# A change to a kernel

A Trainium2 kernel in raw Bass. Each change is traced through the code before it is run; then its result is given, and at the end why.

## The inputs

From the reference program:

~~~python
kernel_name = 'mk_metaformer_d1_conv_nhwc768_r2_ca2980'
~~~

The reference program's inputs, by name, type and shape:

~~~text
x: float32 [1, 48, 48, 384]
L0_conv_qkv_w: float32 [384, 1152]
L0_conv_qkv_b: float32 [1152]
L0_conv_proj_w: float32 [384, 384]
L0_conv_proj_b: float32 [384]
L0_conv_rel_pos_h: float32 [95, 32]
L0_conv_rel_pos_w: float32 [95, 32]
L0_ffn_Wg: float32 [384, 8]
L0_ffn_bg: float32 [8]
L0_ffn_W1: float32 [8, 384, 1536]
L0_ffn_b1: float32 [8, 1536]
L0_ffn_W2: float32 [8, 1536, 384]
L0_ffn_b2: float32 [8, 384]
~~~

## The kernel

This version passes the check below. Parts that the changes do not touch are left out, as marked.

~~~python
from contextlib import ExitStack
import concourse.bass as bass
from concourse import mybir
F32 = mybir.dt.float32
F32R = mybir.dt.float32r
ACT = mybir.ActivationFunctionType
ALU = mybir.AluOpType
AX = mybir.AxisListType
P = 128
SIDE = 48
S = SIDE * SIDE
C = 384
KC = C // P
HEADS = 12
HD = C // HEADS
TILES = S // P
TB = 384
BLOCKS = S // TB
TPB = TB // P
QK_TILES = 2 * KC
HPT = P // HD
# ... lines 22 to 26 left out
def phase_qkv(nc, x, qkv_w, qkv_b, qkv_b_t, qk_hi_d, qk_lo_d, v_d):
    GT = 6
    LN_STEPS = 7
    with ExitStack() as ctx:
        def sb(name, shape, dt=F32):
            return ctx.enter_context(nc.sbuf_tensor(name, shape, dt))
        def sem(name):
            return ctx.enter_context(nc.semaphore(name))
        x_sb = sb("x_sb", [P, TILES, C])
        xn = [sb(f"xn{i}", [P, TPB, C]) for i in range(2)]
        stats = [sb(f"stats{i}", [P, TPB, 6]) for i in range(2)]
# ... lines 38 to 53 left out
        v_sb = sb("v_sb", [P, HEADS, TILES, VW], F32R)
        ps_t = ctx.enter_context(nc.psum_tensor("ps_t", [P, KC, 512], F32))
        ps_y = ctx.enter_context(nc.psum_tensor("ps_y", [P, 3, 512], F32))
# ... lines 57 to 78 left out
        block = ctx.enter_context(nc.Block())
        x_v = x.rearrange("(t p) c -> p t c", p=P)
        qk_hi_v = qk_hi_d.rearrange("(m p) n -> p m n", p=P)
        qk_lo_v = qk_lo_d.rearrange("(m p) n -> p m n", p=P)
# ... lines 83 to 108 left out
        def _(pool):
            for par in range(2):
                pool.sem_inc(st_out[par], 48)
# ... lines 112 to 159 left out
        def _(dve):
# ... lines 161 to 165 left out
            def measured(blk, par):
                for t in range(TPB):
                    last = dve.bn_stats(stats[par][:, t, :], row(blk, t))
                step(last, blk, 1)
                dve.sem_inc(aggr_go, 1)
                for t in range(TPB):
                    last = dve.bn_aggr(mv[par][:, t, :], stats[par][:, t, :])
# ... lines 173 to 211 left out
            dve.sem_inc(vf_ok, TPB)
# ... lines 213 to 244 left out
                    if m < 3:
                        pe.wait_ge(vf_ok, TPB * blk + m + 1)
                    else:
                        pe.wait_ge(lo_ok, OPB * blk + m - 2)
                    cut = slice(m * P, (m + 1) * P)
                    for n, (w, v) in enumerate([(w_hi, hi), (w_hi, lo), (w_lo, hi)]):
                        for k in range(KC):
                            last = pe.matmul(ps_y[:, m % 3, 0:TB], w[:, k, cut], v[:, k, :],
                                             start=(n + k == 0), stop=(n == 2 and k == KC - 1))
                    last.then_inc(y_ok, 1)
                if not last_block:
                    transposed(blk + 1, 1 - par)
                for t in range(TPB):
                    pe.wait_ge(lo_ok, OPB * blk + t + 4)
                    cut = slice(t * P, (t + 1) * P)
                    for n, (v, w) in enumerate([(hi, w_hi), (hi, w_lo), (lo, w_hi)]):
                        for k in range(KC):
                            last = pe.matmul(ps_y[:, t, 0:TB], v[:, k, cut], w[:, k, 2 * C:3 * C],
                                             start=(n + k == 0), stop=(n == 2 and k == KC - 1))
                    last.then_inc(y_ok, 1)
            pe.wait_ge(ident_ok, 2)
            transposed(0, 0)
            pe.wait_ge(w_lo_ok, 1)
            pe.wait_ge(wv_lo_ok, 1)
            for i in range(0, BLOCKS // 2 - 1):
                for par in range(2):
                    projected(2 * i + par, par)
            projected(BLOCKS - 2, 0)
            projected(BLOCKS - 1, 1, last_block=True)
QB = 2 * TB
QBLOCKS = S // QB
VARIANTS = TILES // 3
VROWS = SIDE // VARIANTS
OALL_HEADS = HEADS - 2
EARLY = 2 * HPT
LATE = HEADS - 1 - EARLY
FIRST_TILE = 27
SPLITS_AT = [11, 14]
WEIGHTS_AT = [1, 2]
SCALES_AT = [11, 12, 13, 14, 15, 16, 21, 22, 23]
SPLIT_EARLY = 2
TOP = 2 * HD + SIDE + VROWS + 1
UNITS = QBLOCKS * TILES
LEAD = 3
LOW_LEAD = 2
POOL_EVERY = 3
SHIFT = 12
RING = 4
def one_hots(pool, key_hi, key_rest, hot, done):
    made = 0
    half = SIDE // 2
    column, row, each = [[0, half], [-1, SIDE]], [[-1, half], [0, SIDE]], [[0, half], [0, SIDE]]
    row_mod = [[0, VARIANTS // 2], [-1, VROWS], [0, SIDE]]
    for keys, rows, fills in ((key_hi, P, lambda y: [(-HD, column), (-(HD + SIDE) - y, row)]),
                              (key_rest, TOP, lambda y: [(-2 * HD, column), (-(2 * HD + SIDE), row_mod), (-(TOP - 1), each)])):
        for y in (0, half):
            pool.memset(hot, 0.0).then_inc(done, 1)
            made += 1
            steps = fills(y)
            for n, (base, pattern) in enumerate(steps):
                src = hot[0:rows, :]
                dst = keys[:, y * SIDE:(y + half) * SIDE] if n == len(steps) - 1 else src
                def shaped(v):
                    return (v.rearrange("p (y x) -> p y x", x=SIDE) if len(pattern) == 2 else
                            v.rearrange("p (v y x) -> p v y x", y=VROWS, x=SIDE))
                pool.wait_ge(done, made)
                pool.affine_select(out=shaped(dst), in_=shaped(src), compare_op=ALU.not_equal, fill=1.0, base=base,
                                   pattern=pattern, channel_multiplier=1).then_inc(done, 1)
# ... lines 313 to 319 stand in the diff
        def sem(name):
            return ctx.enter_context(nc.semaphore(name))
        K3 = 3 * HD
        NQ = HPT * SIDE
        CPB = 4
        RINGS = 4
        WIDE = 256
        FILLS = 2 * SIDE // CPB
        GROUPS = HEADS // HPT
        Q_PARTS = 4
        OUTS = (32 * HPT, 64 * HPT)
        ORDER = (1, 0)
        tab_raw = sb("tab_raw", [K3, 2, REL])
        tab_hi = sb("tab_hi", [K3, 2, REL], F32R)
        tab = sb("tab", [K3, 2, REL], F32R)
        hot = sb("hot0", [P, S // 2])
        neg_lo = sb("neg_lo", [P, 1])
        LOW_AT = 64
        q_sb = [sb(f"q_sb{i}", [K3, HPT, S], F32R) for i in range(2)]
        out_both = [room[0:LOW_AT + SIDE, :, :].bitcast(F32R), sb("out_both", [LOW_AT + SIDE, HPT, S], F32R)[:]]
        out_hi = [o[0:SIDE] for o in out_both]
        out_lo = [o[LOW_AT:LOW_AT + SIDE] for o in out_both]
        ps = ctx.enter_context(nc.psum_tensor("ps", [P, RINGS, CPB, WIDE], F32))
        tab_in = sem("tab_in")
        mask_ok = sem("mask_ok")
        hot_ok = sem("hot_ok2")
        tab_hi_ok = sem("tab_hi_ok")
        tab_ok = sem("tab_ok")
        q_in = [[sem(f"q_in{n}_{i}") for i in range(Q_PARTS)] for n in range(2)]
        q_twice = sem("q_twice")
# ... lines 350 to 356 stand in the diff
            for r in range(3):
                sp.dma_start(tab_raw[r * HD:(r + 1) * HD, :, :], rel_t.rearrange("a d n -> d a n")).then_inc(tab_in, 16)
            def load_q(g):
                if g >= 2:
                    sp.wait_ge(ps_ok, FILLS * (g - 1) + 1)
                for part in range(Q_PARTS):
                    cols = slice(part * S // Q_PARTS, (part + 1) * S // Q_PARTS)
                    for r, src in ((0, qk_hi_d), (2, qk_lo_d)):
                        sp.dma_start(q_sb[g % 2][r * HD:(r + 1) * HD, :, cols].bitcast(F32),
                                     src[g * P:(g + 1) * P, cols].rearrange("(h d) n -> d h n", d=HD)).then_inc(q_in[g % 2][part], 16)
# ... lines 367 to 372 stand in the diff
                    for h in range(HPT):
                        for o, d in ((out_hi, rel_hi_d), (out_lo, rel_lo_d)):
# ... lines 375 to 382 stand in the diff
                pool.sem_inc(r_out[a], OUTS[a])
            pool.sem_inc(ps_ok, 1)
            pool.memset(neg_lo[:], 0.0).then_inc(mask_ok, 1)
            pool.wait_ge(mask_ok, 1)
            pool.memset(neg_lo[HD:2 * HD, :], -1.0).then_inc(mask_ok, 1)
            pool.wait_ge(mask_ok, 2)
            def twice(g):
                for part in range(Q_PARTS):
                    cols = slice(part * S // Q_PARTS, (part + 1) * S // Q_PARTS)
                    pool.wait_ge(q_in[g % 2][part], 32 * (g // 2) + 32)
                    pool.tensor_copy(q_sb[g % 2][HD:2 * HD, :, cols], q_sb[g % 2][0:HD, :, cols].bitcast(F32)).then_inc(q_twice, 1)
            twice(0)
            twice(1)
            pool.wait_ge(q_twice, 2 * Q_PARTS)
            one_hots(pool, key_hi, key_rest, hot[:], hot_ok)
            twice(2)
        @block.tensor
        def _(pe):
            pe.wait_ge(tab_ok, 1)
            for g in range(0, GROUPS):
                for f in range(FILLS):
                    a, ring = ORDER[f // (FILLS // 2)], f % RINGS
                    if a == 1 and f * CPB % (SIDE // Q_PARTS) == 0:
                        part = f * CPB // (SIDE // Q_PARTS)
                        pe.wait_ge(q_in[g % 2][part], 32 * (g // 2) + 32)
                        pe.wait_ge(q_twice, Q_PARTS * g + part + 1)
                    pe.wait_ge(r_lo, FILLS * g + f + 1)
                    for n in range(CPB):
                        c = (f * CPB + n) % SIDE
                        own = slice(c, S, SIDE) if a == 0 else slice(c * SIDE, (c + 1) * SIDE)
                        last = pe.matmul(ps[0:SIDE, ring, n, 0:NQ],
                                         tab[:, a, SIDE - 1 - c:REL - c], q_sb[g % 2][:, :, own], start=True, stop=True)
                    last.then_inc(ps_ok, 1)
        def places(o, f):
            c = f * CPB % SIDE
            v = o.rearrange("r h (y x) -> r h y x", x=SIDE)
            if ORDER[f // (FILLS // 2)] == 0:
                return v[:, :, :, c:c + CPB]
            return v[:, :, c:c + CPB, :].rearrange("r h c x -> r c h x")
        def results(f):
            v = ps[0:SIDE, f % RINGS, :, 0:NQ].rearrange("r c (h y) -> r c h y", h=HPT)
            return v.rearrange("r c h y -> r h y c") if ORDER[f // (FILLS // 2)] == 0 else v
        @block.scalar
        def _(act):
            act.wait_ge(tab_in, 48)
            act.copy(tab_hi[:], tab_raw[:]).then_inc(tab_hi_ok, 1)
            for g in range(0, GROUPS):
                for f in range(FILLS):
                    a = ORDER[f // (FILLS // 2)]
                    if f % (FILLS // 2) == 0:
                        act.wait_ge(r_out[a], OUTS[a] * (g + 1))
                    act.wait_ge(ps_ok, FILLS * g + f + 2)
                    act.copy(places(out_hi[a], f), results(f)).then_inc(r_hi, 1)
        @block.vector
        def _(dve):
            dve.sem_inc(r_lo, RINGS)
            dve.wait_ge(mask_ok, 2)
            dve.wait_ge(tab_hi_ok, 1)
            dve.scalar_tensor_tensor(tab[:], tab_hi[:].bitcast(F32), neg_lo[0:K3, :], tab_raw[:], ALU.mult, ALU.add).then_inc(tab_ok, 1)
            for g in range(0, GROUPS):
                for f in range(FILLS):
                    a = ORDER[f // (FILLS // 2)]
                    dve.wait_ge(r_hi, FILLS * g + f + 1)
# ... lines 446 to 458 stand in the diff
        val = [sb(f"val{i}", [P, TILES, VW], F32R) for i in range(2)]
        p_hi = [sb(f"p_hi{i}", [P, 2, TB], F32R) for i in range(RING)]
        p_lo = [sb(f"p_lo{i}", [P, 2, TB], F32R) for i in range(RING)]
        p_both = sb("p_f", [P, 2, 2, TB])
        p_f = [p_both[:, i, :, :] for i in range(2)]
        hot = p_both[:].rearrange("p i c n -> p (i c n)")[:, 0:S // 2]
        ident = sb("ident2", [P, P])
        mx = [sb(f"mx{i}", [P, 6, 6]) for i in range(QBLOCKS)]
        neg_m = [sb(f"neg_m{i}", [P, 6]) for i in range(QBLOCKS)]
        neg_mt = [sb(f"neg_mt{i}", [6, P], F32R) for i in range(QBLOCKS)]
        o_t = [nc.alloc_sbuf_tensor_at(f"o_t{i}", [VW, 2, TB], F32, offset=OT_AT + i * 2 * TB * 4) for i in range(2)]
        ot_hi, ot_lo = [nc.alloc_sbuf_tensor_at(n, [VW, 2, TB], F32R, offset=OT_AT + i * 2 * TB * 4) for i, n in enumerate(("ot_hi", "ot_lo"))]
        w_hi = sb("pw_hi", [P, KC, C], F32R)
        w_lo = sb("pw_lo", [P, KC, C], F32R)
        own_w_hi = sb("own_w_hi", [VW, C + 2], F32R)
        own_w_lo = sb("own_w_lo", [VW, C + 2], F32R)
        flat_early = sb("flat_early", [P, EARLY * S // P])
        flat_late = sb("flat_late", [P, LATE * S // P])
        rec = sb("rec", [P, TILES])
        freed = val[0][:].rearrange("p t w -> p (t w)")
        part_hi = [freed[:, i * C:(i + 1) * C].rearrange("p (k n) -> p k n", k=KC) for i in range(3)]
        part_hi.append(sb("part_hi", [P, KC, P], F32R)[:])
        raw = nc.alloc_sbuf_tensor_at("raw_weights", [P, KC * C + C + 2], F32, offset=ROOM_AT + KC * S * 4)
        raw_w = raw[:, 0:KC * C].rearrange("p (k n) -> p k n", k=KC)
        raw_own = raw[0:VW, KC * C:KC * C + C + 2]
        share = nc.alloc_sbuf_tensor_at("share", [P, KC, S], F32, offset=RING_AT)
        lows = nc.alloc_sbuf_tensor_at("lows", [P, KC, S], F32R, offset=ROOM_AT)
        ps_s = ctx.enter_context(nc.psum_tensor("ps_s", [P, 4, 512], F32))
        ps_m = ctx.enter_context(nc.psum_tensor("ps_m", [P, 2, 512], F32))
        ps_o = ctx.enter_context(nc.psum_tensor("ps_o", [P, 2, 512], F32))
        ident_ok = sem("ident_ok")
        hi_in = [sem(f"hi_in{i}") for i in range(2)]
        kv_in = [sem(f"kv_in{i}") for i in range(2)]
        rest_in = [sem(f"rest_in{i}") for i in range(QBLOCKS)]
        m_out = sem("m_out")
        hot_ok = sem("hot_ok")
        s_ok = sem("s_ok")
        hi_ok = sem("p_hi_ok")
        f_ok = sem("f_ok")
        lo_dve = sem("p_lo_dve")
        lo_pool = sem("p_lo_pool")
        pv_ok = sem("pv_ok")
        mm_ok = sem("mm_ok")
        mx_ok = sem("mx_ok")
        neg_ok = sem("neg_ok")
        turned = sem("turned2")
        negt_ok = sem("negt_ok")
        acc_a = sem("acc_a")
        acc_d = sem("acc_d")
        high_out = [sem(f"high_out{i}") for i in range(2)]
        ot_out = [sem(f"ot_out{i}") for i in range(2)]
        low_out = [sem(f"low_out{i}") for i in range(2)]
        raw_zero = sem("raw_zero")
        raw_in = sem("raw_in")
        w_split = sem("w_split")
        w_low = sem("w_low")
        sums_in = sem("sums_in")
        rec_ok = sem("rec_ok")
        rec_out = sem("rec_out")
        early_in = sem("early_in")
        late_in = sem("late_in")
        spread_in = [sem(f"spread_in{c}") for c in range(KC)]
        scaled = sem("scaled")
        x_in = [sem(f"x_in2_{b}") for b in range(QBLOCKS)]
        part_ok = sem("part_ok")
        low_ok = sem("low_ok")
        tail_mm = sem("tail_mm")
        evicted = sem("evicted")
        rec_made = sem("rec_made")
        block = ctx.enter_context(nc.Block())
        loop_heads = OALL_HEADS
        ACC = QBLOCKS * (HEADS - 1) + 1
        TPQ = TILES // QBLOCKS
# ... lines 532 to 556 left out
        def _(sp):
            def load_hi(h, par):
                rows = bass.ds(h * HD, HD)
                krows = bass.ds(C + h * HD, HD)
                sp.dma_start(key_hi[par][0:HD, :].bitcast(F32), qk_hi_d[krows, :]).then_inc(hi_in[par], 16)
                sp.dma_start(query_hi[par][0:HD, :].bitcast(F32), qk_hi_d[rows, :]).then_inc(hi_in[par], 16)
                sp.dma_start(query_hi[par][HD:P, :].bitcast(F32), rel_hi_d[bass.ds(h, 1), :, :].rearrange("a r n -> (a r) n")).then_inc(hi_in[par], 16)
            def load_kv(h, par):
                krows = bass.ds(C + h * HD, HD)
                sp.dma_start(key_rest[par][0:HD, :].bitcast(F32), qk_hi_d[krows, :]).then_inc(kv_in[par], 16)
                sp.dma_start(key_rest[par][HD:2 * HD, :].bitcast(F32), qk_lo_d[krows, :]).then_inc(kv_in[par], 16)
                sp.dma_start(val[par][:].bitcast(F32).rearrange("p t w -> p (t w)"), v_d[bass.ds(h, 1), :, :].rearrange("a p n -> (a p) n")).then_inc(kv_in[par], 16)
            def load_rest(h, b):
                rows = bass.ds(h * HD, HD)
                dst = query_rest[b]
                cols = slice(b * QB, (b + 1) * QB)
                def shared(src):
                    return src.rearrange("r (a n) -> r a n", a=1).broadcast_to([src.shape[0], VARIANTS, QB])
                rel = rel_lo_d[bass.ds(h, 1), :, cols].rearrange("a r n -> (a r) n")
                sp.dma_start(dst[0:HD, :, :].bitcast(F32), shared(qk_lo_d[rows, cols])).then_inc(rest_in[b], 16)
                sp.dma_start(dst[HD:2 * HD, :, :].bitcast(F32), shared(qk_hi_d[rows, cols])).then_inc(rest_in[b], 16)
                sp.dma_start(dst[2 * HD:2 * HD + SIDE, :, :].bitcast(F32), shared(rel[0:SIDE, :])).then_inc(rest_in[b], 16)
                sp.dma_start(dst[2 * HD + SIDE:TOP - 1, :, :].bitcast(F32),
                             rel[SIDE:2 * SIDE, :].rearrange("(v r) n -> r v n", r=VROWS)).then_inc(rest_in[b], 16)
            def load_max(h, b):
                row = m_d[bass.ds(h, 1), b * QB:(b + 1) * QB]
                sp.wait_ge(negt_ok, QBLOCKS * h + b + 1)
                sp.dma_start(row.rearrange("a (t p) -> (a t) p", p=P), neg_mt[b][:].bitcast(F32)).then_inc(m_out, 16)
                sp.wait_ge(m_out, 16 * (QBLOCKS * h + b + 1))
                sp.dma_start(query_rest[b][TOP - 1:TOP, :, :].bitcast(F32),
                             row.rearrange("r (a n) -> r a n", a=1).broadcast_to([1, VARIANTS, QB])).then_inc(rest_in[b], 16)
            def store(h, par, b):
                g = (QBLOCKS * par + b) % 2
                sp.wait_ge(acc_a, QBLOCKS * h + b + 2)
                sp.wait_ge(acc_d, QBLOCKS * h + b + 2)
                sp.dma_start(o_d[bass.ds(h * HD, HD), b * QB:(b + 1) * QB], o_t[g][0:HD, :, :].rearrange("r c n -> r (c n)")).then_inc(high_out[g], 16)
                sp.dma_start(sums_d[bass.ds(h, 1), b * QB:(b + 1) * QB],
                             o_t[g][VW - 1:VW, :, :].rearrange("r c n -> r (c n)")).then_inc(ot_out[g], 16)
            def load_weights():
                sp.wait_ge(raw_zero, 3)
                sp.dma_start(raw_w[:, 0:KC - 1, :], proj_w[0:(KC - 1) * P, :].rearrange("(k p) n -> p k n", p=P)).then_inc(raw_in, 16)
                sp.dma_start(raw_w[0:P - HD, KC - 1, :], proj_w[(KC - 1) * P:C - HD, :]).then_inc(raw_in, 16)
                sp.dma_start(raw_w[P - HD:P - HD + 1, KC - 1, :], proj_b.rearrange("(a n) -> a n", a=1)).then_inc(raw_in, 16)
                for r in range(2):
                    sp.dma_start(raw_own[r * HD:(r + 1) * HD, 0:C], proj_w[C - HD:C, :]).then_inc(raw_in, 16)
            def flat(d, first, heads):
                return d[first:first + heads, :].rearrange("h n -> (h n)").rearrange("(p n) -> p n", p=P)
            def load_x(g):
                rows = slice(g * TPQ, (g + 1) * TPQ)
                sp.wait_ge(scaled, QBLOCKS * (g + 1))
                sp.dma_start(x1[:, rows, :], x.rearrange("(t p) c -> p t c", p=P)[:, rows, :]).then_inc(x_in[g], 16)
            def joins(n):
                for g in range(2):
                    sp.wait_ge(ot_out[g], 16 * ((n + 1 - g) // 2))
                    sp.wait_ge(low_out[g], 16 * ((n + 1 - g) // 2))
            def spread(c, heads):
                for h in range(heads):
                    row = rec_d[c * HPT + h:c * HPT + h + 1, :].broadcast_to([HD, S])
                    sp.dma_start(share[h * HD:(h + 1) * HD, c, :], row).then_inc(spread_in[c], 16)
            def rest(h, par):
                sp.wait_ge(pv_ok, UNITS * h + RING)
                load_kv(h + 1, 1 - par)
                for b in range(QBLOCKS):
                    if b == QBLOCKS - 1 and h < HEADS - 2:
                        sp.wait_ge(s_ok, UNITS * (h + 1))
                        load_hi(h + 2, par)
                    store(h, par, b)
                    if h == HEADS - 2 and b == 0:
                        joins(QBLOCKS * EARLY)
                        sp.dma_start(flat_early[:], flat(sums_d, 0, EARLY)).then_inc(sums_in, 16)
                    sp.wait_ge(s_ok, UNITS * h + TILES * (b + 1))
                    load_rest(h + 1, b)
                    if h == HEADS - 2 and b == 0:
                        for c in range(2):
                            sp.dma_start(room[:, c, :], o_d[c * P:(c + 1) * P, :]).then_inc(early_in, 16)
                    if h == HEADS - 2 and b == 1:
                        sp.wait_ge(rec_ok, 1)
                        sp.dma_start(flat(rec_d, 0, EARLY), flat_early[:]).then_inc(rec_out, 16)
                    if b < 2:
                        load_max(h + 1, b)
                if h == HEADS - 2:
                    sp.wait_ge(s_ok, UNITS * (h + 1))
                    sp.wait_ge(rec_out, 16)
                    for c in range(2):
                        spread(c, HPT)
                    joins(QBLOCKS * (HEADS - 1))
                    sp.dma_start(flat_late[:], flat(sums_d, EARLY, LATE)).then_inc(sums_in, 16)
                    sp.wait_ge(raw_zero, 5)
                    sp.dma_start(room[0:P - HD, 2, :], o_d[2 * P:C - HD, :]).then_inc(late_in, 16)
                    sp.wait_ge(rec_ok, 2)
                    sp.dma_start(flat(rec_d, EARLY, LATE), flat_late[:]).then_inc(rec_out, 16)
                    sp.wait_ge(rec_out, 32)
                    spread(2, LATE)
                load_max(h + 1, 2)
                if h == HEADS - 4:
                    load_weights()
# ... lines 653 to 664 stand in the diff
            load_max(0, 2)
            for h in range(loop_heads):
                rest(h, h % 2)
            rest(HEADS - 2, 0)
        @block.gpsimd
        def _(pool):
            pool.memset(ident[:], 0.0).then_inc(ident_ok, 1)
            pool.wait_ge(ident_ok, 1)
            pool.affine_select(out=ident[:], in_=ident[:], compare_op=ALU.not_equal, fill=1.0, base=0,
                               pattern=[[-1, P]], channel_multiplier=1).then_inc(ident_ok, 1)
            one_hots(pool, key_hi[1], key_rest[1], hot, hot_ok)
            def joined(n):
                h, b = n // QBLOCKS, n % QBLOCKS
                g = n % 2
                pool.wait_ge(high_out[g], 16 * (n // 2) + 16)
                pool.dma_start(o_d[h * HD:(h + 1) * HD, b * QB:(b + 1) * QB], o_t[g][HD:2 * HD, :, :].rearrange("r c n -> r (c n)"),
                               accum_op=ALU.add).then_inc(low_out[g], 16)
            FIRST = 3 * POOL_EVERY
            JOIN = 8
            pool.memset(raw_w[P - HD:P, KC - 1, :], 0.0).then_inc(raw_zero, 1)
            pool.memset(raw_own, 0.0).then_inc(raw_zero, 1)
            pool.wait_ge(raw_zero, 2)
            pool.memset(raw_own[VW - 1:VW, C:C + 2], 1.0).then_inc(raw_zero, 1)
            pool.wait_ge(raw_zero, 3)
            pool.memset(room[P - HD:P, 2, :], 0.0).then_inc(raw_zero, 1)
            pool.wait_ge(raw_zero, 4)
            pool.memset(room[P - HD:P - HD + 1, 2, :], 1.0).then_inc(raw_zero, 1)
            pool.wait_ge(raw_zero, 5)
            def split_weights(n):
                if n == 0:
                    pool.wait_ge(raw_in, 80)
                pool.tensor_copy((w_hi[:], own_w_hi[:])[n], (raw_w, raw_own)[n]).then_inc(w_split, 1)
            def high_part(t):
                if t % TPQ == 0:
                    pool.wait_ge(scaled, 7 + t // TPQ)
                if t >= len(part_hi):
                    pool.wait_ge(tail_mm, number_of["all", t - len(part_hi)] + 1)
                pool.tensor_copy(part_hi[t % len(part_hi)], room[:, 0:KC, t * P:(t + 1) * P]).then_inc(part_ok, 1)
            def head(h, par, last=False):
                for idx in range(FIRST - 1, UNITS + FIRST - 1, POOL_EVERY):
                    if idx < UNITS:
                        low(pool, UNITS * h + idx, par, idx)
                    elif not last:
                        low(pool, UNITS * h + idx, 1 - par, idx - UNITS)
                    n = QBLOCKS * h + idx // TILES - 1
                    if idx % TILES == JOIN and idx < UNITS and 0 <= n < QBLOCKS * (HEADS - 1):
                        joined(n)
                    if h == HEADS - 2:
                        if idx in SPLITS_AT:
                            split_weights(SPLITS_AT.index(idx))
                    if last:
                        for t in range(TILES):
                            if idx <= unit_of["all", t] - 2 < idx + POOL_EVERY:
                                high_part(t)
            for idx in range(POOL_EVERY - 1, FIRST - 1, POOL_EVERY):
                low(pool, idx, 0, idx)
            for h in range(loop_heads):
                head(h, h % 2)
            head(HEADS - 2, 0)
            head(HEADS - 1, 1, last=True)
        @block.tensor
        def _(pe):
            def half(tp, s, c, ps):
                tile = slice(s // 3 * P, (s // 3 + 1) * P)
                keys = slice(s % 3 * QB + c * TB, s % 3 * QB + (c + 1) * TB)
                pe.matmul(ps[:, c, 0:TB], query_hi[tp][:, tile], key_hi[tp][:, keys], start=True, stop=True).then_inc(mm_ok, 1)
            def scores(n, par, idx, turn=None):
                b, j = idx // TILES, idx % TILES
                bank = 2 * (idx % 2)
                pe.wait_ge(f_ok, n + 1)
                if turn is not None:
                    pe.transpose(ps_s[0:6, bank, TB:TB + P], neg_m[turn][:], ident[:])
                for c in range(2):
                    pe.matmul(ps_s[:, bank + c, 0:TB], key_hi[par][:, j * P:(j + 1) * P],
                              query_hi[par][:, b * QB + c * TB:b * QB + (c + 1) * TB], start=True, stop=False)
                for c in range(2):
                    last = pe.matmul(ps_s[:, bank + c, 0:TB], key_rest[par][:, j * P:(j + 1) * P],
                                     query_rest[b][:, j // 3, c * TB:(c + 1) * TB], start=False, stop=True)
                last.then_inc(s_ok, 1)
            def pv(h, par, idx):
                j, r = idx % TILES, (2 * par + idx) % RING
                pe.wait_ge(*lo_done(h, idx))
                for part in (p_hi, p_lo):
                    for c in range(2):
                        last = pe.matmul(ps_o[0:VW, c, 0:TB], val[par][:, j, :], part[r][:, c, :],
                                         start=(j == 0 and part is p_hi), stop=(j == TILES - 1 and part is p_lo))
                last.then_inc(pv_ok, 1)
            def tail(kind, t):
                n = number_of[kind, t]
                if n == 0:
                    pe.wait_ge(mx_ok, 2 * UNITS * HEADS)
# ... lines 756 to 771 left out
            def head(h, par, last=False):
                for k in range(UNITS):
# ... lines 774 to 776 left out
                    if not (last and up != par):
# ... lines 778 to 782 left out
                        if turn is not None:
                            pe.wait_ge(neg_ok, QBLOCKS * (h + (turn < 2)) + turn + 1)
# ... lines 785 to 788 left out
                    if maxima:
                        if s == 0:
                            pe.wait_ge(hi_in[tp], 48 * ((h + 1) // 2 + 1))
# ... lines 792 to 797 left out
                    if k % TILES == 0:
                        made = QBLOCKS * h + (k // TILES if not last else 2 * (k // TILES)) + 1
# ... lines 800 to 810 left out
            pe.wait_ge(hi_in[0], 48)
# ... lines 812 to 831 left out
            head(HEADS - 2, 0)
            head(HEADS - 1, 1, last=True)
        @block.scalar
        def _(act):
# ... lines 836 to 846 left out
            def head(h, par, last=False):
                for k in range(UNITS):
                    if k % TILES == TILES - 1:
                        b = k // TILES
                        g = (QBLOCKS * par + b) % 2
                        act.wait_ge(pv_ok, UNITS * h + k + 1 + RING)
                        if last:
                            if b == 0:
                                for i in range(2):
                                    act.wait_ge(ot_out[i], 16 * ((QBLOCKS * h + 1 - i) // 2))
                                    act.wait_ge(low_out[i], 16 * ((QBLOCKS * h + 1 - i) // 2))
# ... lines 858 to 861 left out
                        else:
                            if QBLOCKS * h + b >= 2:
                                act.wait_ge(ot_out[g], 16 * ((QBLOCKS * h + b) // 2))
                                act.wait_ge(low_out[g], 16 * ((QBLOCKS * h + b) // 2))
# ... lines 866 to 869 left out
            act.sem_inc(acc_a, 1)
            act.sem_inc(f_ok, 2)
# ... lines 872 to 874 left out
            act.wait_ge(hot_ok, HOT_STEPS)
# ... lines 876 to 879 left out
            head(HEADS - 2, 0)
            head(HEADS - 1, 1, last=True)
        @block.vector
        def _(dve):
# ... lines 884 to 900 left out
            def scale(n):
                c, cols = n // QBLOCKS, slice(n % QBLOCKS * QB, (n % QBLOCKS + 1) * QB)
# ... lines 903 to 907 left out
                if n % QBLOCKS == 0:
                    dve.wait_ge(spread_in[c], 16 * (HPT if c < 2 else LATE))
                dve.tensor_tensor(room[0:rows, c, cols], room[0:rows, c, cols], share[0:rows, c, cols], ALU.mult).then_inc(scaled, 1)
            def low_part(t):
                dve.wait_ge(part_ok, t + 1)
                piece = room[:, 0:KC, t * P:(t + 1) * P]
                dve.tensor_tensor(lows[:, :, t * P:(t + 1) * P], piece, part_hi[t % len(part_hi)].bitcast(F32), ALU.subtract).then_inc(low_ok, 1)
            def added(kind, t):
                n = number_of[kind, t]
                if kind == "all":
# ... lines 918 to 920 left out
                    dve.tensor_tensor(x1[:, t, :], ps_m[:, n % 2, 0:C], x1[:, t, :], ALU.add).then_inc(evicted, 1)
                else:
# ... lines 923 to 926 left out
                    dve.scalar_tensor_tensor(x1[:, t, :], ps_m[:, n % 2, 0:C], rec[:, t:t + 1], x1[:, t, :], ALU.mult, ALU.add).then_inc(evicted, 1)
                    if t > 0:
                        measured(t - 1)
            def measured(t):
                dve.wait_ge(evicted, number_of["own", t] + 1)
                dve.bn_stats(stats[:, t, :], x1[:, t, :])
            def head(h, par, last=False):
                for k in range(UNITS):
                    if k % TILES == TILES - 1:
                        b = k // TILES
                        g = (QBLOCKS * par + b) % 2
# ... lines 938 to 943 left out
                        else:
                            if QBLOCKS * h + b >= 2:
                                dve.wait_ge(ot_out[g], 16 * ((QBLOCKS * h + b) // 2))
                                dve.wait_ge(low_out[g], 16 * ((QBLOCKS * h + b) // 2))
                            dve.tensor_copy(o_t[g][:, 1, :], ps_o[0:VW, 1, 0:TB]).then_inc(acc_d, 1)
                    if h == HEADS - 2 and k == TILES + 8:
# ... lines 950 to 981 left out
            dve.sem_inc(acc_d, 1)
            dve.sem_inc(pv_ok, RING)
# ... lines 984 to 990 left out
            head(HEADS - 2, 0)
            head(HEADS - 1, 1, last=True)
# ... lines 993 to 1007 left out
PERSIST_AT = ROOM_AT + HPT * S * 4
RING_AT = 81888
HALF = 4 * CHUNKS * PIECE
STATS_AT = RING_AT - 448
# ... lines 1012 to 1028 left out
class Sparse:
    def __init__(self, nc, ctx, w1_u, b1_t, w2_u, b2, out, x1, stats):
        def sem(name):
            return ctx.enter_context(nc.semaphore(name))
        sb = Place(nc, PERSIST_AT, RING_AT)
# ... lines 1034 to 1048 left out
        self.stats = stats
        self.ring = nc.alloc_sbuf_tensor_at("w_ring", [P, 2 * HALF], F32R, offset=RING_AT)
        self.x1 = x1
# ... lines 1052 to 1072 left out
def phase_gates(nc, gate_w, gate_b, xn_d, moe):
    with ExitStack() as ctx:
        def sem(name):
            return ctx.enter_context(nc.semaphore(name))
        x1, stats, ident = moe.x1, moe.stats, moe.ident
# ... lines 1078 to 1086 left out
        sb = Place(nc, WORK_AT, FIRST_AT)
# ... lines 1088 to 1094 left out
        before = sb("before", [P, P], F32R)
# ... lines 1096 to 1140 left out
        ps_t = [ctx.enter_context(nc.psum_tensor(f"ps_t{i}", [P, KC, 512], F32)) for i in range(2)]
        ps_g = ctx.enter_context(nc.psum_tensor("ps_g", [P, 2, 512], F32))
# ... lines 1143 to 1166 left out
        block = ctx.enter_context(nc.Block())
        @block.sync
        def _(sp):
# ... lines 1170 to 1182 left out
            for blk in range(BLOCKS):
                tiles = slice(blk * TPB, (blk + 1) * TPB)
                sp.dma_start(moe.out.rearrange("(t p) c -> p t c", p=P)[:, tiles, :], x1[:, tiles, :]).then_inc(moe.x1_out, 16)
# ... lines 1186 to 1290 left out
        def _(dve):
# ... lines 1292 to 1296 left out
            dve.sem_inc(lt_ok, 2)
            for t in range(TILES):
                last = dve.bn_aggr(mv[:, t, :], stats[:, t, :])
# ... lines 1300 to 1307 left out
            def normalised(blk, par):
                for t in range(TPB):
                    tile = bass.ds(TPB * blk + t, 1)
                    last = dve.tensor_scalar(xn[par][:, t, :], x1[:, tile, :].rearrange("p a c -> p (a c)"),
# ... lines 1312 to 1412 left out
def phase_experts(nc, xn_d, moe):
# ... lines 1414 to 1416 left out
    with ExitStack() as ctx:
        def sem(name):
            return ctx.enter_context(nc.semaphore(name))
        sb = Place(nc, ROOM_AT, PERSIST_AT)
# ... lines 1421 to 1432 left out
        ps_z = ctx.enter_context(nc.psum_tensor("ps_z", [P, 2, 512], F32))
        ps_h = ctx.enter_context(nc.psum_tensor("ps_h", [P, 2, FB, P], F32))
        ps_o = ctx.enter_context(nc.psum_tensor("ps_o3", [P, 2, 512], F32))
        ps_x = ctx.enter_context(nc.psum_tensor("ps_x", [P, 512], F32))
# ... lines 1437 to 1450 left out
        block = ctx.enter_context(nc.Block())
# ... lines 1452 to 1573 left out
                needs(act, t_ok, u - 1)
                act.copy(z_sb[u % 2][:].rearrange("p b n -> p (b n)"), ps_z[:, u % 2, :]).then_inc(zc_ok, 1)
            def gelus(u):
                s, c = u // CHUNKS, u % CHUNKS
                if c == 0:
                    at_bias[s] = act.value_load(moe.at_bias[0:1, s:s + 1], min_val=0, max_val=FF // P * (EXPERTS - 1))
                act.wait_ge(t_ok, u + 1)
                needs(act, hlo_ok, u - 1)
                for b in range(FB):
                    bias = moe.b1_sb[:, bass.ds(at_bias[s] + (c * FB + b), 1)]
                    last = act.activation(h_f[u % 2][:, b, :], ps_h[:, u % 2, b, :], ACT.Gelu, bias=bias)
                last.then_inc(hf_ok, 1)
            def h_high(u):
                act.wait_ge(hf_ok, u + 1)
                needs(act, y_ok, u - H_RING + 1)
                act.copy(h_hi[u % H_RING][:], h_f[u % 2][:]).then_inc(hhi_ok, 1)
            def y_out(s):
                act.wait_ge(y_ok, CHUNKS * s + CHUNKS)
                needs(act, sc_out, 16 * (s - 1))
                act.activation(y_sb[s % 2][:], ps_o[:, s % 2, 0:C], ACT.Copy, scale=moe.gate_s[:, s:s + 1]).then_inc(ye_ok, 1)
            x_out(0)
            for u in range(UNITS_F + 2):
                if u < UNITS_F:
                    z_out(u)
                if 1 <= u <= UNITS_F:
                    gelus(u - 1)
                if u % CHUNKS == 0 and u // CHUNKS + 1 < SLOTS:
                    x_out(u // CHUNKS + 1)
                if 1 <= u <= UNITS_F:
                    h_high(u - 1)
                if u % CHUNKS == 1 and u >= CHUNKS:
                    y_out(u // CHUNKS - 1)
        @block.vector
        def _(dve):
            for part in range(SPLIT_EARLY, PIECES):
                moe.split_piece(dve, part)
            for e in range(1, EXPERTS):
                if e == 1:
                    dve.wait_ge(moe.x1_out, 16 * BLOCKS)
                else:
                    end = dve.value_load(moe.ends[0:1, e - 2:e - 1], min_val=1, max_val=CHUNKS * SLOTS)
                for part in range(PIECES):
                    if e > 1:
                        dve.wait_ge(y_ok if part % 2 else z_ok, end + part // 2)
                    moe.split_piece(dve, e * PIECES + part)
def program(nc, x, qkv_w, qkv_b, qkv_b_t, proj_w, proj_b, rel_t, gate_w, gate_b, w1_u, b1_t, w2_u, b2, out):
    def dram(name, shape):
        return nc.dram_tensor(name, shape, F32).ap()
    nc.disable_value_cache = True
    qk_hi_d = dram("qk_hi_d", [2 * C, S])
    qk_lo_d = dram("qk_lo_d", [2 * C, S])
    v_d = dram("v_d", [HEADS, P, TILES * VW])
    rel_hi_d = dram("rel_hi_d", [HEADS, 2 * SIDE, S])
    rel_lo_d = dram("rel_lo_d", [HEADS, 2 * SIDE, S])
    m_d = dram("m_d", [HEADS, S])
    o_d = dram("o_d", [C, S])
    sums_d = dram("sums_d", [HEADS, S])
    rec_d = dram("rec_d", [HEADS, S])
    xn_d = dram("xn_d", [S, C])
    phase_qkv(nc, x, qkv_w, qkv_b, qkv_b_t, qk_hi_d, qk_lo_d, v_d)
    with ExitStack() as ctx:
        room = ctx.enter_context(nc.sbuf_tensor("room", [P, HPT, S], F32))
        x1 = nc.alloc_sbuf_tensor_at("x1", [P, TILES, C], F32, offset=RING_AT)
        stats = nc.alloc_sbuf_tensor_at("x1_stats", [P, TILES, 6], F32, offset=STATS_AT)
        with ExitStack() as keys:
            far = [keys.enter_context(nc.sbuf_tensor("key_hi1", [P, S], F32R)),
                   keys.enter_context(nc.sbuf_tensor("key_rest1", [TOP, S], F32R)),
                   keys.enter_context(nc.sbuf_tensor("query_hi1", [P, S], F32R))]
# ... lines 1642 to 1650 stand in the diff
def kernel(**inputs):
    import numpy as np
    import concourse.bacc as bacc
    from concourse.bass_utils import run_bass_kernel_spmd
    a = {k: np.asarray(v) for k, v in inputs.items()}
    laid = {
        "x": a["x"].reshape(S, C),
        "qkv_w": a["L0_conv_qkv_w"],
        "qkv_b": a["L0_conv_qkv_b"],
        "qkv_b_t": a["L0_conv_qkv_b"].reshape(-1, P).T,
        "proj_w": a["L0_conv_proj_w"],
        "proj_b": a["L0_conv_proj_b"],
        "rel_t": np.stack([a["L0_conv_rel_pos_w"][::-1].T, a["L0_conv_rel_pos_h"][::-1].T]),
        "gate_w": a["L0_ffn_Wg"],
        "gate_b": a["L0_ffn_bg"],
        "w1_u": a["L0_ffn_W1"].reshape(EXPERTS, KC, P, CHUNKS, FCH).transpose(0, 3, 2, 1, 4).reshape(-1, P, PIECE),
        "b1_t": a["L0_ffn_b1"].reshape(-1, P).T,
        "w2_u": a["L0_ffn_W2"].reshape(EXPERTS * CHUNKS, FB, P, C).transpose(0, 2, 1, 3).reshape(-1, P, PIECE),
        "b2": a["L0_ffn_b2"],
    }
    laid = {k: np.ascontiguousarray(v) for k, v in laid.items()}
    nc = bacc.Bacc("TRN2", target_bir_lowering=False, num_devices=1)
    aps = {k: nc.dram_tensor(k, v.shape, mybir.dt.from_np(v.dtype), kind="ExternalInput").ap() for k, v in laid.items()}
    out = nc.dram_tensor("out", (S + P, C), F32, kind="ExternalOutput").ap()
    program(nc, **aps, out=out)
    r = run_bass_kernel_spmd(nc, [laid], core_ids=[0])
    return r.results[0]["out"][0:S].reshape(a["x"].shape)
~~~

## The check

Each version is built for the chip and then run in the instruction-level simulator with its race detector on. The run must end, and the outputs must be finite and agree with the reference within bounds. A version can fail by a data race, a semaphore race, a deadlock, NaN or inf, wrong values, a read of memory that it has not written, or a refusal by the build. The simulator fills memory that was never written with NaN and refuses most reads of bytes that still belong to an earlier tile.

## Change 1, to the kernel above

~~~diff
--- before.py
+++ after.py
@@ -313,7 +313,8 @@
                 made += 1
             pool.wait_ge(done, made)
 HOT_STEPS = 14
-def phase_rel(nc, rel_t, qk_hi_d, qk_lo_d, rel_hi_d, rel_lo_d, room, key_hi, key_rest):
+ROWS_OUT = 32 * HPT * (1 + HEADS // HPT)
+def phase_rel(nc, rel_t, qk_hi_d, qk_lo_d, rel_hi_d, rel_lo_d, room, key_hi, key_rest, query_hi, rows_out):
     with ExitStack() as ctx:
         def sb(name, shape, dt=F32):
             return ctx.enter_context(nc.sbuf_tensor(name, shape, dt))
@@ -350,7 +351,8 @@
         ps_ok = sem("ps_ok")
         r_hi = sem("r_hi")
         r_lo = sem("r_lo")
-        r_out = [sem(f"r_out{a}") for a in range(2)]
+        r_out = [rows_out, sem("r_out1")]
+        first_in = sem("first_in")
         block = ctx.enter_context(nc.Block())
         @block.sync
         def _(sp):
@@ -367,6 +369,13 @@
             load_q(0)
             load_q(1)
             for g in range(GROUPS):
+                if g == GROUPS - 1:
+                    for a in range(2):
+                        sp.wait_ge(r_out[a], OUTS[a] * (1 + g))
+                    sp.wait_ge(hot_ok, HOT_STEPS)
+                    sp.dma_start(key_hi[0:HD, :].bitcast(F32), qk_hi_d[C:C + HD, :]).then_inc(first_in, 16)
+                    sp.dma_start(query_hi[0:HD, :].bitcast(F32), qk_hi_d[0:HD, :]).then_inc(first_in, 16)
+                    sp.dma_start(query_hi[HD:P, :].bitcast(F32), rel_hi_d[0:1, :, :].rearrange("a r n -> (a r) n")).then_inc(first_in, 16)
                 for made, a, cols in ((FILLS // 4, 1, slice(0, S // 2)), (FILLS // 2, 1, slice(S // 2, S)), (FILLS, 0, slice(0, S))):
                     sp.wait_ge(r_hi, FILLS * g + made)
                     sp.wait_ge(r_lo, RINGS + FILLS * g + made)
@@ -375,8 +384,8 @@
                             sp.dma_start(d[g * HPT + h, a * SIDE:(a + 1) * SIDE, cols], o[a][:, h, cols].bitcast(F32)).then_inc(r_out[a], 16)
                 if g + 2 < GROUPS:
                     load_q(g + 2)
-            for a in range(2):
-                sp.wait_ge(r_out[a], OUTS[a] * (1 + GROUPS))
+            sp.wait_ge(r_out[1], OUTS[1] * (1 + GROUPS))
+            sp.wait_ge(first_in, 48)
         @block.gpsimd
         def _(pool):
             for a in range(2):
@@ -446,13 +455,13 @@
                     dve.tensor_tensor(places(out_lo[a], f), results(f), places(out_hi[a], f).bitcast(F32),
                                       ALU.subtract).then_inc(r_lo, 1)
 def phase_attention(nc, qk_hi_d, qk_lo_d, rel_hi_d, rel_lo_d, v_d, m_d, o_d, sums_d, rec_d,
-                    key_hi0, key_rest0, far, room, x, proj_w, proj_b, x1, stats):
+                    key_hi0, key_rest0, query_hi0, rows_out, far, room, x, proj_w, proj_b, x1, stats):
     with ExitStack() as ctx:
         def sb(name, shape, dt=F32):
             return ctx.enter_context(nc.sbuf_tensor(name, shape, dt))
         def sem(name):
             return ctx.enter_context(nc.semaphore(name))
-        query_hi = [sb("query_hi0", [P, S], F32R), far[2]]
+        query_hi = [query_hi0, far[2]]
         key_hi = [key_hi0, far[0]]
         key_rest = [key_rest0, far[1]]
         query_rest = [sb(f"query_rest{i}", [TOP, VARIANTS, QB], F32R) for i in range(QBLOCKS)]
@@ -653,12 +662,13 @@
                 if h == HEADS - 2:
                     for g in range(QBLOCKS):
                         load_x(g)
-            load_hi(0, 0)
+            sp.sem_inc(hi_in[0], 48)
             load_kv(0, 0)
-            for b in range(QBLOCKS):
+            for b in range(2):
                 load_rest(0, b)
-            for b in range(2):
                 load_max(0, b)
+            load_rest(0, 2)
+            sp.wait_ge(rows_out, ROWS_OUT)
             sp.wait_ge(hot_ok, HOT_STEPS)
             sp.wait_ge(s_ok, LEAD)
             load_hi(1, 1)
@@ -1642,9 +1652,11 @@
             keys.enter_context(nc.sbuf_tensor("margin", [P, (RING_AT - PERSIST_AT) // 4 - 3 * S], F32))
             key_hi = keys.enter_context(nc.sbuf_tensor("key_hi0", [P, S], F32R))
             key_rest = keys.enter_context(nc.sbuf_tensor("key_rest0", [TOP, S], F32R))
-            phase_rel(nc, rel_t, qk_hi_d, qk_lo_d, rel_hi_d, rel_lo_d, room, key_hi, key_rest)
+            query_hi = keys.enter_context(nc.sbuf_tensor("query_hi0", [P, S], F32R))
+            rows_out = keys.enter_context(nc.semaphore("rows_out"))
+            phase_rel(nc, rel_t, qk_hi_d, qk_lo_d, rel_hi_d, rel_lo_d, room, key_hi, key_rest, query_hi, rows_out)
             phase_attention(nc, qk_hi_d, qk_lo_d, rel_hi_d, rel_lo_d, v_d, m_d, o_d, sums_d, rec_d,
-                            key_hi, key_rest, far, room, x, proj_w, proj_b, x1, stats)
+                            key_hi, key_rest, query_hi, rows_out, far, room, x, proj_w, proj_b, x1, stats)
         moe = Sparse(nc, ctx, w1_u, b1_t, w2_u, b2, out, x1, stats)
         phase_gates(nc, gate_w, gate_b, xn_d, moe)
         phase_experts(nc, xn_d, moe)
~~~

### Trace

1. The hunks in order.
- Hunk 1: new constant `ROWS_OUT`; `phase_rel` gains `query_hi` and `rows_out`.
- Hunk 2: `r_out[0]` becomes the outer semaphore `rows_out`; new semaphore `first_in`.
- Hunk 3: at `g == GROUPS - 1` the sync queue waits on `r_out` and `hot_ok`, then loads `key_hi[0:HD]` and `query_hi` for head 0.
- Hunk 4: the closing wait drops `r_out[0]`, keeps `r_out[1]` and adds `first_in`.
- Hunk 5: `phase_attention` takes `query_hi0` and `rows_out`; `query_hi0` is no longer allocated there.
- Hunk 6: `load_hi(0, 0)` becomes `sp.sem_inc(hi_in[0], 48)`; `load_rest` and `load_max` interleave; a wait on `rows_out` is added.
- Hunk 7: `query_hi0` and `rows_out` are allocated outside both phases.

2. Does `ROWS_OUT` match? HD = 384/12 = 32, HPT = 4, GROUPS = 3. Pool adds OUTS[0] = 128. Each group issues, for a = 0, one column span with 4 heads times 2 outputs, 8 DMAs of 16, which is 128. The total is 128 + 3·128 = 512, and `ROWS_OUT` = 32·4·4 = 512. For a = 1 there are two spans, so 256 per group and 1024 at the end. Both agree.

3. Can the new mid-phase wait hang? At g = 2 it asks `r_out[0]` for 384 and `r_out[1]` for 768. The sources are Pool's start value and groups 0 and 1, all issued already. `hot_ok` must reach 14. `one_hots` makes 2·(1+2) = 6 steps for `key_hi` and 2·(1+3) = 8 for `key_rest`, so 14. Pool reaches it after `twice(0)` and `twice(1)`, whose loads are issued before the loop. `load_q(2)` was issued at the end of g = 0. Nothing there needs a group 2 output, so there is no cycle.

4. Is the early data complete? No group 2 output has been issued at those waits, so 384 and 768 require every DMA of groups 0 and 1 in full. The Trainium skill's DMA page says that only the full count means landed data, and here no later DMA can fill it. `rel_hi_d[0:1]` is head 0, a group 0 result. `query_hi[HD:P]` has 96 rows, equal to 2·SIDE. The `key_hi` loads follow Pool's last write through `hot_ok`. `first_in` ends at 48 from three DMAs and is waited for in full.

5. Does `sp.sem_inc(hi_in[0], 48)` keep the counts? The first PE wait is `pe.wait_ge(hi_in[0], 48)`. The later load for head 2 adds 48, in step with `48 * ((h + 1) // 2 + 1)`. The bytes landed before the previous block's sync program ended.

6. Can the new order in hunk 6 stall? `load_max(0, 0)` waits for `negt_ok` 1, which comes from head 0's maxima. The printed maxima matmul reads `query_hi` and `key_hi` only. `load_rest(0, 1)` then comes before `load_max(0, 1)`, and `load_rest(0, 2)` after it. `s_ok` LEAD = 3 concerns block 0 units, whose rows, values and maximum are issued earlier. The PE start-up is left out, but no printed line makes `negt_ok` 1 or 2 need `rest_in[1]` or `rest_in[2]`. `load_rest(0, b)` reads `rel_lo_d` head 0, covered by step 4. `load_hi(1, 1)` reads head 1, also group 0.

7. Does the space still fit? The margin ends at RING_AT = 81888. `key_hi0`, `key_rest0` and `query_hi0` add 27648, giving 109536. Inside `phase_rel`, `q_sb` takes 73728, `out_both` 36864, `hot0` 4608 and `neg_lo` 4. With REL = 95 inferred, the tables take 2280. The sum is 227020 bytes. The skill gives 229376 bytes active and about 212992 after the descriptor scratch. The passing version's end address is already 217804 here, above 212992, so that size is not the limit for an end address. The sum stays 2356 bytes below the active size. The exact limit is not printed, so a small risk remains.

8. What may be in flight when `phase_rel` ends? The removed wait on `r_out[0]` at 512 covered the last eight DMAs: group 2, a = 0. They are issued last by `sp.dma_start(d[g * HPT + h, a * SIDE:(a + 1) * SIDE, cols], o[a][:, h, cols].bitcast(F32))`. Their destinations are heads 8 to 11 of `rel_hi_d` and `rel_lo_d`, read only after `sp.wait_ge(rows_out, ROWS_OUT)`. That DRAM side is closed.

9. Their sources are `out_hi[0]` = `room[0:48]` and `out_lo[0]` = `room[64:112]`. `room` outlives the phase, so scope exit does not free it. Who writes `room` first in attention? `raw` lies at `ROOM_AT + KC * S * 4`. With `PERSIST_AT = ROOM_AT + HPT * S * 4` marking the room's end, that is the start of `room[:, 3, :]`. Pool, right after `one_hots(...)` and outside any head loop, runs `pool.memset(raw_w[P - HD:P, KC - 1, :], 0.0)`.

10. The overlap in numbers: `raw_w[96:128, 2, :]` covers floats 768 to 1151 of `room[:, 3, :]` on partitions 96 to 127. The DMA of `out_lo[0][:, 3, :]` reads partitions 64 to 111 over all 2304 floats. Partitions 96 to 111 are shared. Next, `pool.memset(raw_own, 0.0)` starts at partition 0, at floats 1152 to 1537, and meets the `out_hi[0][:, 3, :]` source. Then `pool.memset(room[P - HD:P, 2, :], 0.0)` hits partitions 96 to 111 of head slot 2 of `out_lo[0]`.

11. Does anything order these writes behind the DMAs? Pool's printed waits before the first memset are `ident_ok` 1 and the `hot_ok` counts inside `one_hots`, all incremented by Pool itself. The later ones are on `raw_zero`, Pool's own too. The wait for 512 sits on the sync queue, and Pool waits on nothing that follows it. The end of the earlier block orders the engines' programs, but its sync program waited only for `r_out[1]` and `first_in`. Could `first_in` stand in? Its DMAs were issued before the last eight. `r_out[1]` counts other DMAs too. The skill says that DMAs are ordered only by their completion semaphores.

12. Could elapsed time save it? The eight transfers move 8·48·9216 bytes, about 3.5 MB, roughly 8 µs at the fabric rate and more at the HBM rate. Pool first builds key 1's one-hot rows in 14 steps, so on a given run the memset may land later. That is timing and no dependency, and a race detector looks for the missing dependency.

13. Other early uses of `room`: the `early_in` and `late_in` loads come at head 10, long after sync's wait. `lows` and `share` are tail work. The raw weight loads come at h = 8, also after sync's wait. Only Pool's opening memsets are exposed.

14. Weighing: counts, progress and head 0's early loads close, and space has a small unresolved margin. The fault met first is Pool's `raw_w` memset writing `room` bytes that the unwaited group 2 row DMAs still read. The forecast is a data race on SBUF between those DMAs and the Pool memsets.

Verdict before the run: it fails with a data race (chance of passing: 12 in 100).

### Result

The version failed with a data race.

~~~text
RaceCondition: Single-core race (core 0)
WRITE(raw_weights_2124) without proper synchronization with prior op READ(room) that updates rows_out to 512, but this WRITE only waited on rows_out >= 384. The prior op is SDMA packets on HWDGE queue of SP (qSPDynamicHW) engines 0,1,2,3,4,5,6,7,8,9,10,11,12,13,14,15 (#125 on engine 0).
Prior Instruction I-1328 :  SP DMACopy out=[dt.float32@rel_lo_d_set+2433024:[[2304, 48], [1, 2304]]] in=[dt.float32@room_set+596736:[[9216, 48], [1, 2304]]] queue=qSPDynamicHW mode=Copy oob_is_err=True cce_op=AluOpType.bypass single_packet=False ant_dge_precooked=True  update:S[rows_out]+=16
Current Instruction I-2776 :  PL Memset wait:S[hot_ok]>=14 out=[dt.float32@raw_weights_2124_set+148416:[[1538, 32], [1, 384]]] mode=Const constant=0  update:S[raw_zero]++1
~~~

## Trying a fix

Steps 8 to 11 found this. `room_set+596736` is partition 64, float 6912, `out_lo[0]` slot 3, going to head 11; `raw_weights_2124_set+148416` is partition 96, float 768. Only `rows_out >= 384` precedes the Memset, so Pool itself must wait for 512.

~~~diff
--- before.py
+++ after.py
@@ -692,4 +692,5 @@
             FIRST = 3 * POOL_EVERY
             JOIN = 8
+            pool.wait_ge(rows_out, ROWS_OUT)
             pool.memset(raw_w[P - HD:P, KC - 1, :], 0.0).then_inc(raw_zero, 1)
             pool.memset(raw_own, 0.0).then_inc(raw_zero, 1)
~~~

Pool's wait for 512 counts every row DMA in full and stands before its first write into `room`; the later memsets follow in program order. The DMAs are already issued and need nothing from Pool, so no cycle forms, and no count or address changes. The build reached the simulator, so space closed. What remains is a second race in left-out lines, such as a tensor at the unprinted `OT_AT`, or a stall in the reordered loads. Chance of passing: 90 in 100.

The patched version passed the check.

The run confirms that Pool's wait cures the race and that neither `OT_AT` nor the reordered loads hid another fault; the patched version was not run on a chip. It gives up the overlap of the last row DMAs with Pool's opening memsets and the Pool work queued after them. The forecast's "counts every row DMA in full" is too wide: `rows_out` counts those with `a = 0`; the others raise `r_out[1]`, waited for at the phase's end.

## Why change 1 failed

The deciding rule is the one that steps 4 and 11 cite: on a DMA's own semaphore, only the full completion count shows that it has finished. Before change 1 the closing loop waited for both `r_out` semaphores up to `OUTS[a] * (1 + GROUPS)`, so `room` was idle before the attention block. A chip could be harmed too: if a memset overtakes a read, zeros or ones go into `rel_lo_d` or `rel_hi_d`.

The trace in hindsight. Steps 8 to 11 decided it and hold: the dropped wait, the slot 3 alias, the shared partitions and Pool's missing wait.

The runs settle step 7's space doubt, since the failing version already built and reached the simulator, and the reported overlap bears out step 9's inference that `PERSIST_AT` marks the end of `room`. Step 6 rested partly on the left-out start of the PE program; the patched version keeps that order and completes in the simulator.

To carry over. When a phase's closing DMA wait is moved into the next phase on one queue, list the DMAs' source buffers as well as their targets, and check that the moved wait or another one orders every first write to the sources and every first read or write of the targets, on every engine and queue, including accesses through tensors placed at the same address under another name.
